# A change to a kernel

A Trainium2 kernel in raw Bass. Each change is traced through the code before it is run; then its result is given, and at the end why.

## The inputs

The reference program's inputs, by name, type and shape:

~~~text
x: float32 [8, 128, 128]
cond_1024: float32 [8, 128]
fside_Bx1x1024x16_0: float32 [8, 1, 128, 16]
L0_cond_router_W: float32 [256, 8]
L0_cond_router_bias: float32 [8]
L0_cond_w1: float32 [128, 256]
L0_cond_w3: float32 [128, 256]
L0_cond_w2: float32 [256, 128]
L0_cond_W1e: float32 [8, 128, 128]
L0_cond_W2e: float32 [8, 128, 128]
L0_ffn_router_w: float32 [8, 128]
L0_ffn_w1: float32 [128, 1536]
L0_ffn_w2: float32 [1536, 128]
L1_cond_W_z: float32 [128, 128]
L1_cond_U_z: float32 [128, 128]
L1_cond_C_z: float32 [128, 128]
L1_cond_b_z: float32 [128]
L1_cond_W_r: float32 [128, 128]
L1_cond_U_r: float32 [128, 128]
L1_cond_C_r: float32 [128, 128]
L1_cond_b_r: float32 [128]
L1_cond_W: float32 [128, 128]
L1_cond_U: float32 [128, 128]
L1_cond_C: float32 [128, 128]
L1_cond_b: float32 [128]
L1_ffn_W1: float32 [8, 128, 512]
L1_ffn_b1: float32 [8, 512]
L1_ffn_W2: float32 [8, 512, 128]
L1_ffn_b2: float32 [8, 128]
L1_ffn_gate_w: float32 [128, 8]
L1_ffn_gate_b: float32 [8]
L1_ffn_temperature: float32 []
L2_cond_W: float32 [128, 128]
L2_cond_fc_bias: float32 [128]
L2_ffn_gate_w: float32 [128, 8]
L2_ffn_gate_b: float32 [8]
L2_ffn_w1: float32 [8, 128, 512]
L2_ffn_b1: float32 [8, 512]
L2_ffn_w2: float32 [8, 512, 128]
L2_ffn_b2: float32 [8, 128]
L3_cond_Wx: float32 [128, 128]
L3_cond_Wh: float32 [128, 128]
L3_cond_b: float32 [128]
L3_ffn_P_w: float32 [64, 128]
L3_ffn_U1: float32 [12, 64]
L3_ffn_U2: float32 [12, 64]
L3_ffn_U3: float32 [12, 64]
L3_ffn_W1: float32 [12, 512, 128]
L3_ffn_W2: float32 [12, 128, 512]
L3_ffn_b2: float32 [12, 128]
~~~

## The kernel

This version passes the check below. Parts that the changes do not touch are left out, as marked.

~~~python
from contextlib import ExitStack
import concourse.bass as bass
from concourse import mybir
F32 = mybir.dt.float32
F32R = mybir.dt.float32r
ALU = mybir.AluOpType
ACT = mybir.ActivationFunctionType
AX = mybir.AxisListType
P = 128
B, T, D = 8, 128, 128
CT = 32
CHUNKS = T // CT
N = CT * B
TILES = N // P
E = 8
E3 = 12
NR3 = 3
F = 512
Q = F // P
R = 16
DA = 64
LU = E * Q // 2
# ... lines 23 to 32 left out
MID_SLOT = 12
# ... lines 34 to 42 left out
X_BODY = ["w0", "b0", "sum0", "z", "pre", "logits1", "w1", "b1", "logits0", "sum1"]
X_END = (["w0"] + [f"t{e}" for e in range(E, E3)] + ["b0", "sum0", "z", "pre", "logits1", "addr", "w1", "score", "b1"]
         + [f"t{e}" for e in range(E)] + ["dw", "sum1"])
GRU_SLOT = L0_UNITS.index(("F", 5, 0)) + 5
LATE = 3
M_PRO, M_L3 = 2, 4
U_X, Y_L3 = 2, 2 * E3 // 4
def m_l0(*name):
    return M_PRO + X_L0.index(name)
U0_L12 = U_X + len(L0_UNITS)
Y0_L12 = len(L0_DOWNS)
M_START = M_PRO + len(X_L0)
# ... lines 55 to 58 left out
def steps_l0(n):
    first, last = n - GRU_SLOT, L0_SLOTS - 1 - GRU_SLOT
    return [] if first < 0 else [first] if first < last else list(range(first, CT))
def w2_beside(l, u):
    return [E + u - 8] if l == 0 and 8 <= u < 8 + E3 - E else [u - 6] if l == 1 and 6 <= u < 6 + E else []
def at(start, n):
    return slice(start, start + n) if isinstance(start, int) else bass.ds(start, n)
def made_by_act(n):
    return sum(stream == "F" or i > 1 for stream, i, c in L0_UNITS[:n + 1])
class OwnOrder:
    def __init__(self, engine, sem):
        self.engine, self.sem, self.base, self.n = engine, sem, 0, 0
    def __call__(self, instruction):
        instruction.then_inc(self.sem, 1)
        self.n += 1
        self.engine.wait_ge(self.sem, self.base + self.n)
    def enter(self, k, per):
        self.start = self.base + self.n
        self.base, self.n = self.start + k * per, 0
    def leave(self, count, per):
        assert self.n == per, (self.n, per)
        self.base, self.n = self.start + count * per, 0
def adaln_ffn_program(nc, a, out):
    with ExitStack() as ctx:
        def sb(name, shape, dtype=F32, scope=ctx):
            return scope.enter_context(nc.sbuf_tensor(name, shape, dtype))
        def parts(name, shape):
            return sb(name + "_hi", shape, F32R), sb(name + "_lo", shape, F32R)
        def psum(name):
            return ctx.enter_context(nc.psum_tensor(name, [P, 512], F32))
        def sem(name):
            return ctx.enter_context(nc.semaphore(name))
# ... lines 91 to 121 left out
        x1 = sb("x1", [P, T * B])
        h_gru = sb("h_gru", [P, (CT + 1) * B])
# ... lines 124 to 130 left out
        zr_s = sb("zr_s", [P, 2, B])
        rh = sb("rh", [P, B])
        zh = sb("zh", [P, B])
        keep = sb("keep", [P, B])
        cand = sb("cand", [P, B])
        fresh = sb("fresh", [P, B])
        NG = TILES * NR3 * E3
# ... lines 138 to 147 left out
            gru_w = sb("gru_w", [P, 3, D], scope=early)
            gru_u = sb("gru_u", [P, 3, D], scope=early)
# ... lines 150 to 191 left out
        U = [psum("U0"), psum("U1")]
        Y = [psum("Y0"), psum("Y1")]
        M = [psum("M0"), psum("M1")]
        ZR = psum("ZR")
        HH = psum("HH")
# ... lines 197 to 206 left out
        acc_third, l0_sig, silu_done = sem("acc_third"), sem("l0_sig"), sem("silu_done")
        gru_zr, gru_gates, gru_rh = sem("gru_zr"), sem("gru_gates"), sem("gru_rh")
        gru_hh, gru_cand, gru_h = sem("gru_hh"), sem("gru_cand"), sem("gru_h")
        h_moved = sem("h_moved")
        soft_gap, soft_tanh, comb_ready = sem("soft_gap"), sem("soft_tanh"), sem("comb_ready")
# ... lines 212 to 253 left out
        FIRST, SMALL = len(first_loads), len(small_loads)
        def bank_of(exchanges, name):
            return U[0] if name == "z" else M[(M0_L12 + exchanges.index(name if name != "pre" else "z")) % 2]
        block = ctx.enter_context(nc.Block())
        @block.sync
        def _(sp):
# ... lines 260 to 273 left out
            for g, s in enumerate(("_z", "_r", "")):
                sp.dma_start(gru_w[:, g, :], a["L1_cond_W" + s]).then_inc(ld_gru, 16)
                sp.dma_start(gru_u[:, g, :], a["L1_cond_U" + s]).then_inc(ld_gru, 16)
            sp.dma_start(up[0][:, :, :], a["L1_ffn_W1"].rearrange("e d f -> d e f")).then_inc(ld_l1, 16)
            sp.dma_start(dn[0][:, :, :, :], a["L1_ffn_W2"].rearrange("e (q p) d -> p e q d", p=P)).then_inc(ld_l1, 16)
# ... lines 279 to 283 left out
            with sp.Fori(0, CHUNKS) as c:
                for i in range(TILES):
                    sp.wait_ge(y_free, Y0_L3 + c * Y_L3 + (i + 1) * E3 // 4)
                    for b in range(P // CT):
                        sp.dma_start(out[i * (P // CT) + b, bass.ds(c * CT, CT), :],
                                     acc_a[b * CT:(b + 1) * CT, i, :]).then_inc(out_done, 16)
            sp.wait_ge(out_done, CHUNKS * B * 16)
        @block.gpsimd
        def _(pool):
# ... lines 293 to 298 left out
            pool.memset(ones_row[:, :], 1.0).then_inc(consts, 1)
            pool.memset(h_gru[:, 0:B], 0.0).then_inc(consts, 1)
            pool.affine_select(out=ident[:, :], in_=ident[:, :], compare_op=ALU.not_equal, fill=1.0,
                               base=0, pattern=[[-1, P]], channel_multiplier=1).then_inc(consts, 1)
            sbv = sel_batch[:, :].rearrange("p (t b) -> p t b", b=B)
            pool.affine_select(out=sbv, in_=sbv, compare_op=ALU.not_equal, fill=1.0,
                               base=0, pattern=[[0, CT], [-1, B]], channel_multiplier=1).then_inc(consts, 1)
            rm = rank_mask[:, 0:B]
            own(pool.affine_select(out=rm, in_=rm, compare_op=ALU.is_ge, fill=0.0,
                                   base=0, pattern=[[-R, B]], channel_multiplier=1))
            pool.affine_select(out=rm, in_=rm, compare_op=ALU.is_ge, fill=0.0,
                               base=R - 1, pattern=[[R, B]], channel_multiplier=-1).then_inc(consts, 1)
            for t, n in ((earlier8, E), (earlier12, E3)):
                pool.affine_select(out=t[:, :, :], in_=t[:, :, :], compare_op=ALU.is_gt, fill=0.0,
                                   base=0, pattern=[[1, n], [-1, n]], channel_multiplier=0).then_inc(consts, 1)
            pool.wait_ge(h_moved, 2)
            own(pool.memset(sel_expert[:, :, :].bitcast(F32), 0.0))
            pool.affine_select(out=sel_expert[:, :, :], in_=sel_expert[:, :, :], compare_op=ALU.not_equal, fill=1.0,
                               base=0, pattern=[[-1, E3], [0, P]], channel_multiplier=1).then_inc(l3_consts, 1)
            def scaled_low(c, j):
                pool.wait_ge(scaled_hi, c * (E3 // 2) + j + 1)
                nc.gpsimd.tensor_tensor(out=scaled[1][:, 2 * j:2 * j + 2, :].rearrange("p e n -> p (e n)"),
                                        in0=weighted[:, j % 2, :],
                                        in1=scaled[0][:, 2 * j:2 * j + 2, :].rearrange("p e n -> p (e n)"),
                                        op=ALU.subtract).then_inc(scaled_all, 1)
            def hidden_low(c, half):
                pool.wait_ge(l3_hid_hi, 2 * c + half + 1)
                nc.gpsimd.tensor_tensor(out=hid3[1][:, half, :], in0=gated[:, half, :], in1=hid3[0][:, half, :],
                                        op=ALU.subtract).then_inc(l3_hid_all, 1)
            for j in range(E3 // 2):
                scaled_low(0, j)
            with pool.Fori(0, CHUNKS - 1) as c:
                for half in range(2):
                    hidden_low(c, half)
                for j in range(E3 // 2):
                    scaled_low(c + 1, j)
            for half in range(2):
                hidden_low(CHUNKS - 1, half)
        @block.scalar
        def _(sc):
            sc.wait_ge(m_free, M_PRO)
            nc.scalar.activation(sig_a[:, 0:T * B // P * E], score[:, 0:T * B // P * E], ACT.Sigmoid).then_inc(l0_sig, 1)
            def gru_gates_of(chunk, t):
                sc.wait_ge(gru_zr, chunk * CT + t + 1)
                zr = ZR[:, :].rearrange("p (g n) -> p g n", g=2)[:, :, at(t * B, B)]
                nc.scalar.activation(zr_s[:, :, :], zr, ACT.Tanh, scale=0.5).then_inc(gru_gates, 1)
            def gru_cand_of(chunk, t):
                sc.wait_ge(gru_hh, chunk * CT + t + 1)
                nc.scalar.activation(cand[:, :], HH[:, at(t * B, B)], ACT.Tanh).then_inc(gru_cand, 1)
            def rnn_step(chunk, t):
                step = chunk * CT + t
                sc.wait_ge(rnn_pre, step + 1)
                nc.scalar.activation(h3[:, at((step + 1) * B, B)], ZR[:, t * B:(t + 1) * B], ACT.Tanh).then_inc(rnn_h, 1)
            def hidden_l0(n):
                stream, i, k = L0_UNITS[n]
                if (stream, i) == ("C", 1):
                    return
                sc.wait_ge(u_full, U_X + n + 1)
                if (stream, i) == ("C", 0):
                    nc.scalar.activation(act[:, :], U[n % 2][:, :], ACT.Tanh, scale=0.5).then_inc(e_full, 1)
                elif stream == "C":
                    nc.scalar.activation(gated[:, n % 4, :], U[n % 2][:, :], ACT.Gelu).then_inc(ga_full, 1)
                else:
                    nc.scalar.activation(relu[:, i % 2, :], U[n % 2][:, :], ACT.Relu).then_inc(relu_done, 1)
            def square_l0(n):
                stream, i, k = L0_UNITS[n]
                if stream == "F":
                    sc.wait_ge(relu_done, k * 6 + i + 1)
                    nc.scalar.activation(gated[:, n % 4, :], relu[:, i % 2, :], ACT.Square).then_inc(ga_full, 1)
            def gru_step(step):
                gru_gates_of(step // CT, step % CT)
                gru_cand_of(step // CT, step % CT)
            def idle(*_):
                pass
            for n in range(L0_SLOTS):
                steps = steps_l0(n)
                for step in steps[:1]:
                    gru_step(step)
                if n < len(L0_UNITS):
                    hidden_l0(n)
                if 5 <= n < len(L0_UNITS) + 5 and L0_UNITS[n - 5][:2] == ("C", 5):
                    sc.wait_ge(m_free, m_l0("logits", L0_UNITS[n - 5][2]) + 1)
                    nc.scalar.activation(sig_a[:, 0:TILES * E], score[:, 0:TILES * E], ACT.Sigmoid).then_inc(l0_sig, 1)
                for step in steps[1:]:
                    gru_gates_of(step // CT, step % CT)
                if n < len(L0_UNITS):
                    square_l0(n)
                for step in steps[1:]:
                    gru_cand_of(step // CT, step % CT)
            def softmax_tanh(count, n):
                sc.wait_ge(soft_gap, count)
                nc.scalar.activation(sig_a[:, 0:n], gap[:, 0:n], ACT.Tanh, scale=0.5).then_inc(soft_tanh, 1)
            def l12(k, exchanges, steps, between):
                for l in range(2):
                    y0 = Y0_L12 + (2 * k + l) * E
                    def hidden(u):
                        sc.wait_ge(u_full, U0_L12 + (2 * k + l) * LU + u + 1)
                        sc.wait_ge(y_full, y0 + u // 2 - 1)
                        for h in range(2):
                            col = l * E * Q + 2 * u + h
                            last = nc.scalar.activation(gated[:, u % 4, h * N:(h + 1) * N], U[u % 2][:, h * N:(h + 1) * N],
                                                        ACT.Gelu, bias=b1T[:, col:col + 1])
                        last.then_inc(hid_full, 1)
# ... lines 402 to 408 left out
                    if l == 0:
# ... lines 410 to 414 left out
                        idx = M0_L12 + k * len(X_BODY) + exchanges.index("pre")
                        sc.wait_ge(m_full, idx + 1)
                        nc.scalar.activation(l2_in[:, :], bank_of(exchanges, "pre")[:, 0:N], ACT.Gelu).then_inc(m_free, 1)
                        between[1](2)
            def gru_beside(chunk):
                def step(t):
                    gru_gates_of(chunk, t)
                    gru_cand_of(chunk, t)
                def steps(l, u):
                    if l == 0 or u >= LATE:
                        step(l * LU + u)
                between = (lambda n: gru_gates_of(chunk, LU + n), lambda n: gru_cand_of(chunk, LU + n))
                return steps, between
            def rnn_beside(l, u):
                for s in (0, 1):
                    rnn_step(l, 2 * u + s)
            with sc.Fori(0, CHUNKS - 1) as k:
                nc.scalar.activation(table[:, :], inv_temp[:, :], ACT.Gelu)
                l12(k, X_BODY, *gru_beside(k + 1))
            l12(CHUNKS - 1, X_END, rnn_beside, (idle, idle))
            def l3(c, step, route_next):
                for half in range(2):
                    for s in range(8):
                        step(half * 8 + s)
                    if half == 0 and route_next:
                        softmax_tanh(2 * CHUNKS + c + 2, TILES * NR3 * E3)
                    sc.wait_ge(u_full, U0_L3 + c * 2 + half + 1)
                    sc.wait_ge(y_full, Y0_L3 + c * Y_L3)
                    nc.scalar.activation(gated[:, half, :], U[half][:, :], ACT.Gelu).then_inc(l3_hid, 1)
                    sc.wait_ge(l3_hid, 2 * c + half + 1)
                    nc.scalar.activation(hid3[0][:, half, :], gated[:, half, :], ACT.Copy).then_inc(l3_hid_hi, 1)
                for s in range(16, CT):
                    step(s)
            with sc.Fori(0, 2) as c:
                l3(c, lambda s: rnn_step(c + 2, s), True)
            l3(2, idle, True)
            l3(CHUNKS - 1, idle, False)
        @block.vector
        def _(dve):
            own = OwnOrder(dve, dve_own)
            v = nc.vector
            def tt(out, in0, in1, op):
                return v.tensor_tensor(out=out, in0=in0, in1=in1, op=op)
            def ts(out, in0, s1, op0, s2=None, op1=None):
                if op1 is None:
                    return v.tensor_scalar(out, in0, s1, None, op0)
                return v.tensor_scalar(out, in0, s1, s2, op0, op1)
            def stt(out, in0, scalar, in1, op0, op1):
                return v.scalar_tensor_tensor(out=out, in0=in0, scalar=scalar, in1=in1, op0=op0, op1=op1)
            def grp(t, g, n):
                return t[:, 0:g * n].rearrange("p (g n) -> p g n", g=g)
            def over(t, g, n):
                return t[:, 0:g].unsqueeze(2).to_broadcast([P, g, n])
            def by_tile(bank):
                return bank[:, 0:TILES * D].rearrange("p (i d) -> p i d", i=TILES)
            def rank_compare(scores, g, n, room):
                s = grp(scores, g, n)
                ca, cb = [t[:, 0:g * n * n].rearrange("p (g a b) -> p g a b", g=g, a=n) for t in room]
                other = s.unsqueeze(2).to_broadcast([P, g, n, n])
                mine = s.unsqueeze(3).to_broadcast([P, g, n, n])
                earlier = earlier8 if n == E else earlier12
                tt(ca, other, mine, ALU.is_gt)
                own(tt(cb, other, mine, ALU.is_equal))
                own(tt(cb, cb, earlier[:, :, :].unsqueeze(1).to_broadcast([P, g, n, n]), ALU.mult))
            def rank_mask_top(g, n, k, room):
                ca, cb = [t[:, 0:g * n * n].rearrange("p (g a b) -> p g a b", g=g, a=n) for t in room]
                own(tt(ca, ca, cb, ALU.add))
                own(v.tensor_reduce(out=grp(rank, g, n), in_=ca, axis=AX.X, op=ALU.add))
                own(ts(mask[:, 0:g * n], rank[:, 0:g * n], k - 0.5, ALU.is_lt))
            def top_mask(scores, g, n, k, room):
                rank_compare(scores, g, n, room)
                rank_mask_top(g, n, k, room)
            def softmax_gaps(g, n):
                own(v.tensor_reduce(out=top[:, 0:g], in_=grp(score, g, n), axis=AX.X, op=ALU.max))
                tt(grp(gap, g, n), grp(score, g, n), over(top, g, n), ALU.subtract).then_inc(soft_gap, 1)
            def softmax_terms(count, g, n):
                m = g * n
                dve.wait_ge(soft_tanh, count)
                own(ts(sig_b[:, 0:m], sig_a[:, 0:m], -1.0, ALU.mult, 1.0, ALU.add))
                own(v.reciprocal(sig_b[:, 0:m], sig_b[:, 0:m]))
                own(stt(sig_a[:, 0:m], sig_a[:, 0:m], 1.0, sig_b[:, 0:m], ALU.add, ALU.mult))
            def softmax_combine(g, n, comb_to):
                m = g * n
                own(tt(sig_a[:, 0:m], sig_a[:, 0:m], mask[:, 0:m], ALU.mult))
                own(v.tensor_reduce(out=den[:, 0:g], in_=grp(sig_a, g, n), axis=AX.X, op=ALU.add))
                own(v.reciprocal(den[:, 0:g], den[:, 0:g]))
                tt(grp(comb_to, g, n), grp(sig_a, g, n), over(den, g, n), ALU.mult).then_inc(comb_ready, 1)
            def gru_reset(chunk, t):
                step = chunk * CT + t
                h = h_gru[:, at(t * B, B)]
                dve.wait_ge(gru_gates, step + 1)
                if not isinstance(step, int) or step:
                    dve.wait_ge(gru_h, step)
                stt(rh[:, :], zr_s[:, 1, :], 1.0, h, ALU.add, ALU.mult).then_inc(gru_rh, 1)
                own(stt(zh[:, :], zr_s[:, 0, :], 1.0, h, ALU.add, ALU.mult))
                own(stt(keep[:, :], zh[:, :], -0.5, h, ALU.mult, ALU.add))
            def gru_update(chunk, t):
                dve.wait_ge(gru_cand, chunk * CT + t + 1)
                own(stt(fresh[:, :], zr_s[:, 0, :], 1.0, cand[:, :], ALU.add, ALU.mult))
                stt(h_gru[:, at((t + 1) * B, B)], fresh[:, :], 0.5, keep[:, :], ALU.mult, ALU.add).then_inc(gru_h, 1)
            for i in range(2):
                dve.wait_ge(u_full, i + 1)
                v.tensor_copy(xT.rearrange("d (t b) -> d b t", b=B)[:, 4 * i:4 * i + 4, :],
                              U[i][:, :].rearrange("d (b t) -> d b t", b=4)).then_inc(u_free, 1)
            dve.wait_ge(m_full, 1)
            own(v.tensor_copy(condT[:, :], M[0][:, 0:B]))
            v.tensor_copy(cond_tok[:, :].rearrange("d (t b) -> d t b", b=B),
                          condT[:, :].unsqueeze(1).to_broadcast([P, P // B, B])).then_inc(set_up, 1)
            own(v.tensor_copy(bc[:, :], M[0][:, B:B + 3 * E + 1]))
            v.tensor_copy(l0f_rw[:, :], M[0][:, 64:64 + E]).then_inc(m_free, 1)
            own(v.reciprocal(inv_temp[:, :], bc[:, 3 * E:]))
            v.tensor_copy(h3[:, 0:B], condT[:, :]).then_inc(set_up, 1)
            dve.wait_ge(consts, 7)
            GX = T * B // P
            SX = GX * E
            dve.wait_ge(m_full, M_PRO)
            v.tensor_copy(score[:, 0:SX], M[1][:, 0:SX]).then_inc(m_free, 1)
            def route_c():
                dve.wait_ge(l0_sig, 1)
                own(tt(grp(gap, GX, E), grp(sig_a, GX, E), bc[:, 0:E].unsqueeze(1).to_broadcast([P, GX, E]), ALU.add))
                top_mask(gap, GX, E, 2, (relu[:, 0, :], relu[:, 1, :]))
                own(tt(comb_x[:, :], sig_a[:, 0:SX], mask[:, 0:SX], ALU.mult))
                own(v.tensor_reduce(out=den[:, 0:GX], in_=grp(comb_x, GX, E), axis=AX.X, op=ALU.add))
                own(ts(okay[:, 0:GX], den[:, 0:GX], 1e-9, ALU.is_gt))
                own(ts(den[:, 0:GX], den[:, 0:GX], 1e-9, ALU.add))
                own(v.reciprocal(den[:, 0:GX], den[:, 0:GX]))
                own(tt(den[:, 0:GX], den[:, 0:GX], okay[:, 0:GX], ALU.mult))
                own(tt(grp(comb_x, GX, E), grp(comb_x, GX, E), over(den, GX, E), ALU.mult))
                own(ts(okay[:, 0:GX], okay[:, 0:GX], -0.5, ALU.mult, 0.5, ALU.add))
                own(tt(grp(mask, GX, E), grp(mask, GX, E), over(okay, GX, E), ALU.mult))
                own(tt(comb_x[:, :], comb_x[:, :], mask[:, 0:SX], ALU.add))
            def add_experts(count, bank, pieces, acc, comb, first=False, part=range(2 * TILES)):
                dve.wait_ge(y_full, count)
                for n, (col, i, e) in enumerate(pieces):
# ... lines 549 to 561 left out
            S = TILES * E
            def f_router_compare(k):
                dve.wait_ge(l0_sig, k + 1)
                rank_compare(sig_a, TILES, E, (cmp_a, cmp_b))
            def f_router_weights():
                own(tt(comb_b[:, :], sig_a[:, 0:S], mask[:, 0:S], ALU.mult))
                own(v.tensor_reduce(out=den[:, 0:TILES], in_=grp(comb_b, TILES, E), axis=AX.X, op=ALU.add))
                own(ts(den[:, 0:TILES], den[:, 0:TILES], 1e-20, ALU.add))
                own(v.reciprocal(den[:, 0:TILES], den[:, 0:TILES]))
                own(tt(grp(comb_b, TILES, E), grp(comb_b, TILES, E), over(den, TILES, E), ALU.mult))
            PAIR = [((i * 2 + e2) * D, e2, i) for e2 in range(2) for i in range(TILES)]
            def finish(n):
                stream, i, k = L0_UNITS[n]
                if (stream, i) == ("C", 0):
                    dve.wait_ge(e_full, k + 1)
                    stt(silu[:, :], act[:, :], 1.0, U[n % 2][:, :], ALU.add, ALU.mult).then_inc(silu_done, 1)
                if (stream, i) == ("C", 1):
                    dve.wait_ge(u_full, U_X + n + 1)
                    dve.wait_ge(silu_done, k + 1)
                    stt(gated[:, n % 4, :], silu[:, :], 0.5, U[n % 2][:, :], ALU.mult, ALU.mult).then_inc(gd_full, 1)
            def add_l0(n, half):
# ... lines 583 to 597 left out
                elif i == 0:
                    if half == 1:
                        add_experts(j + 1, j % 2, [(c, t, e2) for c, e2, t in PAIR], acc_b, comb_b, first=True)
                elif i == 1:
                    add_experts(j + 1, j % 2, [(c, t, 2 + e2) for c, e2, t in PAIR], acc_b, comb_b, part=part)
                elif half == 0:
                    add_experts(j + 1, j % 2, [(t * D, t, 2 + i) for t in range(TILES)], acc_b, comb_b)
            def taken_l0(*name):
                idx = m_l0(*name)
                dve.wait_ge(m_full, idx + 1)
                return M[idx % 2]
            def later_set_up():
# ... lines 610 to 619 left out
                dve.wait_ge(ld_gru, 16 * GRU_LOADS)
                ts(gru_u[:, 2, :], gru_u[:, 2, :], 0.5, ALU.mult).then_inc(set_up, 1)
            def gru_moved(k):
                dve.wait_ge(gru_h, (k + 1) * CT)
                v.tensor_copy(l1_in[:, :], h_gru[:, B:])
                v.tensor_copy(h_gru[:, 0:B], h_gru[:, CT * B:]).then_inc(h_moved, 1)
                dve.wait_ge(h_moved, k + 1)
            def take_sums(n):
# ... lines 628 to 633 left out
                for back in (4, 5):
# ... lines 635 to 637 left out
                    if back == 4 and (stream, i) == ("F", 5):
                        tt(x1[:, k * N:(k + 1) * N], xT[:, k * N:(k + 1) * N], taken_l0("f", k)[:, 0:N], ALU.add).then_inc(m_free, 1)
                    if back == 5 and (stream, i) == ("C", 5):
                        v.tensor_copy(score[:, 0:S], taken_l0("logits", k)[:, 0:S]).then_inc(m_free, 1)
            def route_f(n):
                for back in (6, 7, 8):
                    stream, i, k = L0_UNITS[n - back] if 0 <= n - back < len(L0_UNITS) else ("", 0, 0)
                    if (stream, i) == ("C", 5):
                        if back == 6:
                            f_router_compare(k + 1)
                        elif back == 7:
                            rank_mask_top(TILES, E, 2, (cmp_a, cmp_b))
                        else:
                            f_router_weights()
            def idle(*_):
                pass
            for n in range(L0_SLOTS):
# ... lines 655 to 669 left out
                for step in steps[1:]:
                    gru_update(0, step)
                if CT - 1 in steps:
                    gru_moved(0)
            def routing_scores(l, idx, bank):
                dve.wait_ge(m_full, idx + 1)
                tt(grp(score, TILES, E), grp(bank, TILES, E),
                   bc[:, (1 + l) * E:(2 + l) * E].unsqueeze(1).to_broadcast([P, TILES, E]), ALU.add).then_inc(m_free, 1)
                dve.wait_ge(m_free, idx + 1)
                if l == 0:
                    own(ts(score[:, 0:S], score[:, 0:S], inv_temp[:, 0:1], ALU.mult))
                softmax_gaps(TILES, E)
            def layer(k, exchanges, l):
                m0, y0 = M0_L12 + k * len(X_BODY), Y0_L12 + (2 * k + l) * E
                acc, comb_l, combT = ((acc_a, comb_a, combT_a), (acc_b, comb_b, combT_b))[l]
                def taken(name):
                    dve.wait_ge(m_full, m0 + exchanges.index(name) + 1)
                    return bank_of(exchanges, name)
                def add(e):
                    if e == 0:
                        dve.wait_ge(comb_ready, 2 * k + l + 1)
                    add_experts(y0 + e + 1, e % 2, [(i * D, i, e) for i in range(TILES)], acc, comb_l, e == 0)
# ... lines 692 to 705 left out
                def biases():
                    tt(acc[:, :, :], acc[:, :, :], by_tile(taken(f"b{l}")), ALU.add).then_inc(m_free, 1)
                    dve.wait_ge(m_free, m0 + exchanges.index(f"b{l}") + 1)
                def total():
                    out = (x1, x3)[l]
                    tt(out[:, at(k * N, N)], x1[:, at(k * N, N)], taken(f"sum{l}")[:, 0:N], ALU.add).then_inc(m_free, 1)
                return add, routing, total, taken, biases
            def head(c, steps, more, idx, bank, last_of=None):
# ... lines 714 to 728 left out
            def rest(k, exchanges, steps, more):
                m0 = M0_L12 + k * len(X_BODY)
                reset, update, between = steps
                for l in range(2):
# ... lines 733 to 742 left out
                    if l == 0:
# ... lines 744 to 751 left out
                        tt(z1m[:, :].rearrange("p (t b) -> p t b", b=B), taken("z")[:, 0:N].rearrange("p (t b) -> p t b", b=B),
                           rank_mask[:, 0:B].unsqueeze(1).to_broadcast([P, CT, B]), ALU.mult).then_inc(m_free, 1)
                        between[0](2)
                        between[1](2)
            def gru_beside(chunk):
                def at_step(do):
                    def steps(l, u):
                        if l == 0 or u >= LATE:
                            do(chunk, l * LU + u)
                    return steps
                between = (lambda n: gru_reset(chunk, LU + n), lambda n: gru_update(chunk, LU + n))
                return at_step(gru_reset), at_step(gru_update), between
            def next_head(k, steps, more):
                gru_moved(k + 1)
                head(k + 1, steps, more, M0_L12 + k * len(X_BODY) + X_BODY.index("logits0"), bank_of(X_BODY, "logits0"),
                     layer(k, X_BODY, 1))
# ... lines 768 to 775 left out
            GR = TILES * NR3
            def l3_gather(c):
                dve.wait_ge(rnn_h, (c + 1) * CT)
                v.tensor_copy(l3_in.rearrange("p (b t) -> p b t", b=B),
                              h3[:, at(c * N + B, N)].rearrange("p (t b) -> p b t", b=B)).then_inc(l3_ready, 1)
            def l3_residual(c):
                v.tensor_copy(x3_c.rearrange("p (b t) -> p b t", b=B),
                              x3[:, at(c * N, N)].rearrange("p (t b) -> p b t", b=B)).then_inc(l3_ready, 1)
            def l3_address(idx, bank):
                dve.wait_ge(m_full, idx + 1)
                v.tensor_copy(addr, bank[0:DA, 0:N]).then_inc(m_free, 1)
            def l3_scores(idx, bank):
                dve.wait_ge(m_full, idx + 1)
                v.tensor_copy(score[:, :], bank[:, 0:GR * E3]).then_inc(m_free, 1)
                dve.wait_ge(m_free, idx + 1)
                softmax_gaps(GR, E3)
            def l3_compare():
                rank_compare(score, GR, E3, (l3_cmp_a, l3_cmp_b))
            def l3_mask():
                rank_mask_top(GR, E3, 3, (l3_cmp_a, l3_cmp_b))
            def l3_weights(idx, bank):
                dve.wait_ge(m_full, idx + 1)
                own(v.tensor_copy(dwT[0][:, :], bank[0:E3, 0:N]))
                tt(dwT[1][:, :], bank[0:E3, 0:N], dwT[0][:, :], ALU.subtract)
                v.tensor_copy(dwT_third[:, :], bank[0:E3, N:]).then_inc(m_free, 1)
            def l3_scale(c, j):
                dve.wait_ge(b_full, c * (E3 // 2) + j + 1)
                bank = (HH, U[1])[j % 2]
                done = c * (E3 // 2) + j
                if not isinstance(c, int) or c or j >= 2:
                    dve.wait_ge(scaled_all, done - 1)
                tt(weighted[:, j % 2, :].rearrange("p (e n) -> p e n", e=2), bank[:, :].rearrange("p (e n) -> p e n", e=2),
                   l3_in.unsqueeze(1).to_broadcast([P, 2, N]), ALU.mult).then_inc(b_free, 1)
                dve.wait_ge(b_free, done + 1)
                v.tensor_copy(scaled[0][:, 2 * j:2 * j + 2, :].rearrange("p e n -> p (e n)"),
                              weighted[:, j % 2, :]).then_inc(scaled_hi, 1)
            m_last = M0_L12 + (CHUNKS - 1) * len(X_BODY)
            def take_w2(e):
                dve.wait_ge(m_full, m_last + X_END.index(f"t{e}") + 1)
                w = bank_of(X_END, f"t{e}")[:, :].rearrange("p (q d) -> p q d", q=Q)
                hi, lo = [half[:, :, e % 4, :] for half in l3_dn[e // 4]]
                own(v.tensor_copy(hi, w))
                tt(lo, w, hi, ALU.subtract).then_inc(m_free, 1)
            def beside_last(l, u):
                def exchange(name):
                    return m_last + X_END.index(name), bank_of(X_END, name)
# ... lines 822 to 850 left out
            def l3(c, route_next):
# ... lines 852 to 870 left out
                for i in range(TILES):
                    for g in range(E3 // 4):
# ... lines 873 to 883 left out
                        if route_next:
                            l3_scale(c + 1, j)
            l3(0, True)
            L3_OWN = 32
            with dve.Fori(1, CHUNKS - 1) as c:
                own.enter(c - 1, L3_OWN)
                l3(c, True)
                own.leave(CHUNKS - 2, L3_OWN)
            l3(CHUNKS - 1, False)
        @block.tensor
        def _(pe):
            def mm(out, lhsT, rhs, start=True, stop=True, shared=False):
                return nc.tensor.matmul(out, lhsT, rhs, start=start, stop=stop, skip_group_check=shared)
            def mm3(out, lhsT, rhs, first, last):
                mm(out, lhsT[0], rhs[0], first, False)
                mm(out, lhsT[1], rhs[0], False, False)
                return mm(out, lhsT[0], rhs[1], False, last)
            def tiles(t):
                return [t[:, i * P:(i + 1) * P] for i in range(TILES)]
            def wait_m(idx):
                pe.wait_ge(m_free, idx - 1)
            def transpose_tiles(bank, acc):
                for i in range(TILES):
                    last = nc.tensor.transpose(bank[:, i * P:(i + 1) * P], acc[:, i, :], ident[:, :])
                last.then_inc(m_full, 1)
# ... lines 909 to 911 left out
                for b in range(4):
                    last = nc.tensor.transpose(U[i][:, b * T:(b + 1) * T], x_in[:, 4 * i + b, :], ident[:, :])
                last.then_inc(u_full, 1)
            pe.wait_ge(ld_first, 16 * FIRST)
            mm(M[0][:, 0:B], cond[:, :], ident[0:B, 0:B])
            mm(M[0][:, B:B + 3 * E + 1], ones_row[:, 0:P], rows[:, :])
            mm(M[0][:, 64:64 + E], l0f_rw_in[:, :], ident[0:E, 0:E]).then_inc(m_full, 1)
            pe.wait_ge(u_free, U_X)
            pe.wait_ge(set_up, 1)
            for i in range(T * B // P):
                mm(M[1][:, i * E:(i + 1) * E], xT[:, i * P:(i + 1) * P], l0_rw[:, 0, :], True, False)
                last = mm(M[1][:, i * E:(i + 1) * E], cond_tok[:, :], l0_rw[:, 1, :], False, True)
            last.then_inc(m_full, 1)
            def bank_l0(*name):
                idx = m_l0(*name)
                wait_m(idx)
                return M[idx % 2]
            def later_set_up():
                pe.wait_ge(ld_small, 16 * SMALL)
                m = bank_l0("mid", 0)
                nc.tensor.transpose(m[:, 0:P], l2_v[:, :], ident[:, :])
                nc.tensor.transpose(m[:, P:2 * P], l2_w_in[:, :], ident[:, :]).then_inc(m_full, 1)
                m = bank_l0("mid", 1)
                pe.wait_ge(set_up, 2)
                mm(m[0:B, 0:3 * D], condT[:, :], gru_c[:, :], stop=False)
                mm(m[0:B, 0:3 * D], ones_row[:, 0:B], gru_b_row[:, :], start=False)
                mm(m[0:B, 3 * D:], ident[0:B, 0:B], cond[:, :], stop=False)
                mm(m[0:B, 3 * D:], ones_row[:, 0:B], fc_bias[:, :], start=False).then_inc(m_full, 1)
                m = bank_l0("mid", 2)
                mm(m[:, 0:2 * E * Q], b1_in[:, :], ident[0:2 * E * Q, 0:2 * E * Q])
                mm(m[:, 128:128 + DA], l3_p_in[:, :], ident[0:DA, 0:DA])
                mm(m[0:DA, 256:256 + NR3 * E3], l3_u_in[:, :], ident[0:NR3 * E3, 0:NR3 * E3]).then_inc(m_full, 1)
            def gru_inputs(chunk):
                for g, bank in ((0, ZR[:, 0:N]), (1, ZR[:, N:2 * N]), (2, HH[:, 0:N])):
                    mm(bank, gru_w[:, g, :], x1[:, at(chunk * N, N)], g != 1, False, True)
                    mm(bank, gru_vb[:, g * D:(g + 1) * D], sel_batch[:, :], False, False, True)
            def gru_gates_of(chunk, t):
                step = chunk * CT + t
                if not isinstance(step, int) or step:
                    pe.wait_ge(gru_h, step)
                for g in range(2):
                    last = mm(ZR[:, at(g * N + t * B, B)], gru_u[:, g, :], h_gru[:, at(t * B, B)], False, False, True)
                last.then_inc(gru_zr, 1)
            def gru_cand_of(chunk, t):
                pe.wait_ge(gru_rh, chunk * CT + t + 1)
                mm(HH[:, at(t * B, B)], gru_u[:, 2, :], rh[:, :], False, False, True).then_inc(gru_hh, 1)
            def rnn_inputs(c):
                if not isinstance(c, int) or c:
                    pe.wait_ge(rnn_h, c * CT)
                mm(ZR[:, 0:N], rnn_w[:, 0, :], x3[:, at(c * N, N)], True, False, True)
                mm(ZR[:, 0:N], rnn_b_row[:, :], ones_row[:, :], False, False, True)
            def rnn_step(c, t):
                step = c * CT + t
                if not isinstance(step, int) or step:
                    pe.wait_ge(rnn_h, step)
                mm(ZR[:, t * B:(t + 1) * B], rnn_w[:, 1, :], h3[:, at(step * B, B)], False, False, True).then_inc(rnn_pre, 1)
            def wait_hidden(n):
                stream, i, k = L0_UNITS[n]
                if (stream, i) == ("C", 0):
                    pe.wait_ge(silu_done, k + 1)
                elif (stream, i) == ("C", 1):
                    pe.wait_ge(gd_full, k + 1)
                else:
                    pe.wait_ge(ga_full, made_by_act(n))
            def project_l0(n):
                stream, i, k = L0_UNITS[n]
                if n == 0:
                    pe.wait_ge(ld_l0, 16 * L0_LOADS)
                if (stream, i, k) == ("F", 0, 0):
                    pe.wait_ge(ld_l0f, 16 * L0F_LOADS)
                if (stream, i) == ("F", 0):
                    pe.wait_ge(m_free, m_l0("c", k) + 1)
                if n >= 2:
                    wait_hidden(n - 2)
                for h in range(2):
                    if stream == "F":
                        w = l0f_up[:, (2 * i + h) * P:(2 * i + h + 1) * P]
                    elif i < 2:
                        w = l0_w13[:, i, h * P:(h + 1) * P]
# ... lines 991 to 1031 left out
            def transpose_w1(n):
                for e in [e for e in range(E3) if W1_SLOTS[e] == n]:
                    if e == 0:
                        pe.wait_ge(ld_w1, 16)
                    m = bank_l0("up", e)
                    for q in range(Q):
                        last = nc.tensor.transpose(m[:, q * P:(q + 1) * P],
                                                   stage[:, e * F + q * P:e * F + (q + 1) * P], ident[:, :])
                    last.then_inc(m_full, 1)
            def idle(*_):
                pass
            def gates_of(step):
                if step == 0:
                    pe.wait_ge(set_up, 3)
                    pe.wait_ge(m_free, m_l0("f", 0) + 1)
                    gru_inputs(0)
                gru_gates_of(0, step)
# ... lines 1049 to 1069 left out
                def bank(name):
                    wait_m(m0 + exchanges.index(name))
                    return bank_of(exchanges, name)
                def project(u):
                    if u >= 2:
                        pe.wait_ge(hid_full, h0 + u - 1)
                    for h in range(2):
                        col = (2 * u + h) % Q * P
                        last = mm(U[u % 2][:, h * N:(h + 1) * N], up[l][:, u // 2, col:col + P], x[:, :])
                    last.then_inc(u_full, 1)
                def down(e, i):
                    if i == 0:
                        pe.wait_ge(hid_full, h0 + 2 * e + 2)
                        pe.wait_ge(y_free, y0 + e - 1)
                    for q in range(Q):
                        hid = gated[:, (2 * e + q // 2) % 4, (q % 2) * N + i * P:(q % 2) * N + (i + 1) * P]
                        last = mm(Y[e % 2][:, i * D:(i + 1) * D], hid, dn[l][:, e, q, :], q == 0, q == Q - 1)
                    if i == TILES - 1:
                        last.then_inc(y_full, 1)
                def routing(u):
                    if u == 5 - l:
                        pe.wait_ge(comb_ready, 2 * k + l + 1)
                        m = bank(f"w{l}")
                        for i in range(TILES):
                            last = mm(m[0:E, i * P:(i + 1) * P], comb_l[:, i * E:(i + 1) * E], ident[:, :])
                        last.then_inc(m_full, 1)
                    if (l, u) == (1, 6):
                        biases()
                def biases():
                    pe.wait_ge(m_free, m0 + exchanges.index(f"w{l}") + 1)
                    m = bank(f"b{l}")
                    for i in range(TILES):
                        last = mm(m[:, i * D:(i + 1) * D], combT[:, i * P:(i + 1) * P], b2[l][:, :])
                    last.then_inc(m_full, 1)
                def total():
                    pe.wait_ge(y_free, y0 + E)
                    transpose_tiles(bank(f"sum{l}"), (acc_a, acc_b)[l])
                return project, down, routing, total, biases
            def logits(l, idx, bank):
                wait_m(idx)
                for i, xi in enumerate(tiles((l1_in, l2_in)[l])):
                    last = mm(bank[:, i * E:(i + 1) * E], xi, gate_w[:, l, :])
                last.then_inc(m_full, 1)
            def head(c, steps, after, idx, bank, last_of=None):
                gates, cand, _ = steps
                project = layer(c, X_BODY, 0)[0]
                pe.wait_ge(h_moved, c + 1)
                for u in range(2):
                    gates(0, u)
                    if last_of:
                        last_of[1](E - 1, u)
                    cand(0, u)
                    if u == 0:
                        logits(0, idx, bank)
# ... lines 1124 to 1127 left out
            def rest(k, exchanges, steps, after):
                m0 = M0_L12 + k * len(X_BODY)
                gates, cand, between = steps
                for l in range(2):
                    project, down, routing, total, biases = layer(k, exchanges, l)
# ... lines 1133 to 1135 left out
                    for u in range(2 - 2 * l, LU):
                        gates(l, u)
                        project(u)
                        cand(l, u)
                        if u >= 2:
                            down((u - 2) // 2, u % 2)
                        routing(u)
                        after(l, u)
                    if l == 0:
# ... lines 1145 to 1155 left out
                        pe.wait_ge(m_free, m0 + exchanges.index("sum0") + 1)
                        mm(z[:, 0:N], l2_v[:, :], x1[:, at(k * N, N)]).then_inc(m_full, 1)
                        mm(pre[:, 0:N], l2_wT[:, :], x1[:, at(k * N, N)], False, False, True)
                        between[0](2)
                        pe.wait_ge(m_free, m0 + exchanges.index("z") + 1)
                        mm(pre[:, 0:N], l2_uT[:, :], z1m[:, :], False, True, True).then_inc(m_full, 1)
                        between[1](2)
            def gru_beside(chunk):
                def at_step(do):
                    def steps(l, u):
                        if l == 0 or u >= LATE:
                            do(chunk, l * LU + u)
                    return steps
                between = (lambda n: gru_gates_of(chunk, LU + n), lambda n: gru_cand_of(chunk, LU + n))
                return at_step(gru_gates_of), at_step(gru_cand_of), between
            def next_head(k, steps, after):
                head(k + 1, steps, after, M0_L12 + k * len(X_BODY) + X_BODY.index("logits0"), bank_of(X_BODY, "logits0"),
                     layer(k, X_BODY, 1))
            pe.wait_ge(ld_l1, 16 * L12_LOADS)
            pe.wait_ge(ld_l2, 16 * L12_LOADS)
            pe.wait_ge(gru_h, CT)
            pe.wait_ge(m_free, m_l0("f", 1) + 1)
            gru_inputs(1)
            head(0, gru_beside(1), idle, M_START, M[M_START % 2])
            with pe.Fori(0, CHUNKS - 2) as k:
                rest(k, X_BODY, gru_beside(k + 1), idle)
                pe.wait_ge(gru_h, (k + 2) * CT)
                gru_inputs(k + 2)
                next_head(k, gru_beside(k + 2), idle)
            rest(CHUNKS - 2, X_BODY, gru_beside(CHUNKS - 1), idle)
            def rnn_first(l, u):
                if u == l == 0:
                    rnn_inputs(0)
                rnn_step(l, 2 * u)
            def rnn_second(l, u):
                rnn_step(l, 2 * u + 1)
            m_last = M0_L12 + (CHUNKS - 1) * len(X_BODY)
            def transpose_w2(e):
                if e == E:
                    pe.wait_ge(ld_w2, 16)
                idx, bank = m_last + X_END.index(f"t{e}"), bank_of(X_END, f"t{e}")
                wait_m(idx)
                for q in range(Q):
                    last = nc.tensor.transpose(bank[:, q * P:(q + 1) * P],
                                               stage[:, e * F + q * P:e * F + (q + 1) * P], ident[:, :])
                last.then_inc(m_full, 1)
            def between_last(n):
                if n == 1:
                    rnn_inputs(1)
            def beside_last(l, u):
                def exchange(name):
                    return m_last + X_END.index(name), bank_of(X_END, name)
                if l == 1:
                    if u == 2:
                        l3_address(0, *exchange("addr"))
                    if u == 5:
                        l3_scores(*exchange("score"))
                for e in w2_beside(l, u):
                    transpose_w2(e)
                if (l, u) == (1, 13):
                    l3_weights(0, *exchange("dw"))
            def l3_address(c, idx, bank):
                pe.wait_ge(l3_ready, 2 * c + 1)
                wait_m(idx)
                mm(bank[0:DA, 0:N], l3_pT[:, :], l3_in).then_inc(m_full, 1)
            def l3_scores(idx, bank):
                pe.wait_ge(m_free, idx)
                for i in range(TILES):
                    last = mm(bank[:, i * NR3 * E3:(i + 1) * NR3 * E3], addr[:, i * P:(i + 1) * P], l3_uT[:, :])
                last.then_inc(m_full, 1)
            def l3_weights(c, idx, bank):
                pe.wait_ge(comb_ready, 2 * CHUNKS + 1 + c)
                wait_m(idx)
                for half, r in enumerate((0, 2)):
                    for i in range(TILES):
                        w = (i * NR3 + r) * E3
                        last = mm(bank[0:E3, half * N + i * P:half * N + (i + 1) * P], comb[:, w:w + E3], ident[:, :])
                last.then_inc(m_full, 1)
            def l3_broadcast(c, j):
                if not isinstance(c, int) or c or j >= 2:
                    pe.wait_ge(b_free, c * (E3 // 2) + j - 1)
                for h in range(2):
                    for part in range(2):
                        last = mm((HH, U[1])[j % 2][:, h * N:(h + 1) * N], sel_expert[:, 2 * j + h, :], dwT[part][:, :],
                                  part == 0, part == 1)
                last.then_inc(b_full, 1)
# ... lines 1242 to 1308 left out
_INS = ["x", "cond_1024", "fside_Bx1x1024x16_0", "L0_cond_router_W", "L0_cond_router_bias", "L0_cond_w1", "L0_cond_w3",
# ... lines 1310 to 1315 left out
def kernel(**inputs):
# ... lines 1317 to 1321 left out
    for name in _INS:
        arr = np.atleast_1d(np.ascontiguousarray(inputs[name]))
        arrays[name + "_dram"] = arr
        aps[name] = nc.dram_tensor(name + "_dram", arr.shape, F32, kind="ExternalInput").ap()
    out = nc.dram_tensor("out_dram", (B, T, D), F32, kind="ExternalOutput").ap()
# ... lines 1327 to 1330 left out
~~~

## The check

Each version is built for the chip and then run in the instruction-level simulator with its race detector on. The run must end, and the outputs must be finite and agree with the reference within bounds. A version can fail by a data race, a semaphore race, a deadlock, NaN or inf, wrong values, a read of memory that it has not written, or a refusal by the build. The simulator fills memory that was never written with NaN and refuses most reads of bytes that still belong to an earlier tile.

## Change 1, to the kernel above

~~~diff
--- before.py
+++ after.py
@@ -339,12 +339,14 @@
             sc.wait_ge(m_free, M_PRO)
             nc.scalar.activation(sig_a[:, 0:T * B // P * E], score[:, 0:T * B // P * E], ACT.Sigmoid).then_inc(l0_sig, 1)
             def gru_gates_of(chunk, t):
-                sc.wait_ge(gru_zr, chunk * CT + t + 1)
-                zr = ZR[:, :].rearrange("p (g n) -> p g n", g=2)[:, :, at(t * B, B)]
-                nc.scalar.activation(zr_s[:, :, :], zr, ACT.Tanh, scale=0.5).then_inc(gru_gates, 1)
+                step = chunk * CT + t
+                sc.wait_ge(gru_zr, 2 * step + 1)
+                nc.scalar.activation(zr_s[:, 1, :], HH[:, at(t * B, B)], ACT.Tanh, scale=0.5).then_inc(gru_gates, 1)
+                sc.wait_ge(gru_zr, 2 * step + 2)
+                nc.scalar.activation(zr_s[:, 0, :], ZR[:, at(t * B, B)], ACT.Tanh, scale=0.5).then_inc(gru_gates, 1)
             def gru_cand_of(chunk, t):
                 sc.wait_ge(gru_hh, chunk * CT + t + 1)
-                nc.scalar.activation(cand[:, :], HH[:, at(t * B, B)], ACT.Tanh).then_inc(gru_cand, 1)
+                nc.scalar.activation(cand[:, :], HH[:, at(N + t * B, B)], ACT.Tanh).then_inc(gru_cand, 1)
             def rnn_step(chunk, t):
                 step = chunk * CT + t
                 sc.wait_ge(rnn_pre, step + 1)
@@ -502,10 +504,11 @@
             def gru_reset(chunk, t):
                 step = chunk * CT + t
                 h = h_gru[:, at(t * B, B)]
-                dve.wait_ge(gru_gates, step + 1)
+                dve.wait_ge(gru_gates, 2 * step + 1)
                 if not isinstance(step, int) or step:
                     dve.wait_ge(gru_h, step)
                 stt(rh[:, :], zr_s[:, 1, :], 1.0, h, ALU.add, ALU.mult).then_inc(gru_rh, 1)
+                dve.wait_ge(gru_gates, 2 * step + 2)
                 own(stt(zh[:, :], zr_s[:, 0, :], 1.0, h, ALU.add, ALU.mult))
                 own(stt(keep[:, :], zh[:, :], -0.5, h, ALU.mult, ALU.add))
             def gru_update(chunk, t):
@@ -942,19 +945,18 @@
                 mm(m[:, 128:128 + DA], l3_p_in[:, :], ident[0:DA, 0:DA])
                 mm(m[0:DA, 256:256 + NR3 * E3], l3_u_in[:, :], ident[0:NR3 * E3, 0:NR3 * E3]).then_inc(m_full, 1)
             def gru_inputs(chunk):
-                for g, bank in ((0, ZR[:, 0:N]), (1, ZR[:, N:2 * N]), (2, HH[:, 0:N])):
-                    mm(bank, gru_w[:, g, :], x1[:, at(chunk * N, N)], g != 1, False, True)
+                for g, bank in ((0, ZR[:, 0:N]), (1, HH[:, 0:N]), (2, HH[:, N:2 * N])):
+                    mm(bank, gru_w[:, g, :], x1[:, at(chunk * N, N)], g != 2, False, True)
                     mm(bank, gru_vb[:, g * D:(g + 1) * D], sel_batch[:, :], False, False, True)
             def gru_gates_of(chunk, t):
                 step = chunk * CT + t
                 if not isinstance(step, int) or step:
                     pe.wait_ge(gru_h, step)
-                for g in range(2):
-                    last = mm(ZR[:, at(g * N + t * B, B)], gru_u[:, g, :], h_gru[:, at(t * B, B)], False, False, True)
-                last.then_inc(gru_zr, 1)
+                for g in (1, 0):
+                    mm((ZR, HH)[g][:, at(t * B, B)], gru_u[:, g, :], h_gru[:, at(t * B, B)], False, False, True).then_inc(gru_zr, 1)
             def gru_cand_of(chunk, t):
                 pe.wait_ge(gru_rh, chunk * CT + t + 1)
-                mm(HH[:, at(t * B, B)], gru_u[:, 2, :], rh[:, :], False, False, True).then_inc(gru_hh, 1)
+                mm(HH[:, at(N + t * B, B)], gru_u[:, 2, :], rh[:, :], False, False, True).then_inc(gru_hh, 1)
             def rnn_inputs(c):
                 if not isinstance(c, int) or c:
                     pe.wait_ge(rnn_h, c * CT)
~~~

### Trace

1. The diff, hunk by hunk.
- Hunk 1 (ScalarE): `gru_gates_of` becomes two Tanh activations. The first reads r from `HH[:, t*B]` into `zr_s[:, 1, :]` after `gru_zr >= 2*step+1`. The second reads z from `ZR[:, t*B]` into `zr_s[:, 0, :]` after `gru_zr >= 2*step+2`. Each increments `gru_gates`. `gru_cand_of` reads `HH` at `N + t*B`.
- Hunk 2 (VectorE): `gru_reset` waits `gru_gates >= 2*step+1` before `rh`, and `>= 2*step+2` before `zh`.
- Hunk 3 (TensorE): `gru_inputs` puts z in `ZR[:, 0:N]`, r in `HH[:, 0:N]` and the candidate in `HH[:, N:2N]`, with start `g != 2`. `gru_gates_of` issues g = 1 then g = 0, each incrementing `gru_zr`. `gru_cand_of` writes `HH` at `N + t*B`.

2. Shapes. N = 32·8 = 256. `ZR` and `HH` are [128, 512] fp32, one 2 KiB bank each. At t = 0, r takes HH columns 0..7, the candidate HH 256..263 and z ZR 0..7. At t = 31 they take 248..255, 504..511 and 248..255. All are inside the tensors. The new activations read [128, 8] from PSUM and write [128, 8] of `zr_s` in SBUF, which is legal for ScalarE. No buffer is added.

3. Do the start flags lose a partial sum? The Trainium skill, "PSUM — Partial Sum Buffer", states that a starting matmul clears the written-bits of its whole bank, and that one without start adds where the bit is set and overwrites where it is clear.
- g = 0: start on ZR, writes 0..255; the bias matmul adds.
- g = 1: start on HH clears the bank and writes 0..255; the bias adds.
- g = 2: no start; columns 256..511 have clear bits, so it overwrites and sets them; the bias adds.
The step matmuls are all `False, False`, so they add onto set bits. Only one start falls on each bank per chunk, and on HH it comes before both groups. No sum is lost.

4. Weights against targets. `(ZR, HH)[g]` with `gru_u[:, g, :]`: g = 1 sends `_r` to HH 0..255, where `gru_inputs` put `gru_w[:, 1, :]`. g = 0 sends `_z` to ZR. ScalarE writes r to `zr_s[:, 1, :]`, which `rh` reads, and z to `zr_s[:, 0, :]`, which `zh` and `fresh` read. The mapping agrees on all three engines.

5. Do the counts of `gru_zr` mean what the waits assume? TensorE alone increments it, twice a step. Step 0 gives 1 (r), 2 (z); step 32 gives 65, 66; step 127 gives 255, 256. ScalarE waits 1, 2; 65, 66; 255, 256. The same PSUM page states that matmuls start and complete in program order, so 2·step+1 is the r matmul's increment. The next step's pair is held behind `pe.wait_ge(gru_h, step)`, so it cannot fill the count.

6. `gru_gates` follows the same numbers, from ScalarE alone. Can the z activation's increment supply 2·step+1? The same page calls the ScalarE queue a strict FIFO, and both activations have the same shape, with r first and z behind its own later wait. The next step's increments need `gru_h >= step+1`, which follows `zh` and so follows the wait for 2·step+2. Each value belongs to one instruction. The largest value rises from 128 to 256. The Trainium skill does not say what the largest semaphore value is; `dve_own` takes three increments per GRU step, 384 from these alone, in the passing code, so 256 lies within a range already reached.

7. Bank HH within a step: can ScalarE read while TensorE writes?
- r matmul, then ScalarE's r read after `gru_zr >= 2*step+1`.
- During that read TensorE's next GRU matmul is z, into ZR, another bank.
- The candidate matmul waits `gru_rh >= step+1`. `rh` waits `gru_gates >= 2*step+1`, the completion of the r read.
- The candidate read waits `gru_hh >= step+1`.
- The next r matmul waits `gru_h >= step+1`, which follows `gru_cand >= step+1`, the completion of the candidate read.
Every access to HH lies on one chain. The `gru_inputs` matmuls precede the r matmul of t = 0 on TensorE, so its increment covers them.

8. Bank ZR. The z read waits 2·step+2. The next write, the z matmul of step+1, waits `gru_h >= step+1`. That increment comes from `gru_update`, after `zh`, which stands behind `gru_gates >= 2*step+2` and is closed by `own`. The read is complete before the write.

9. Chunk edges. `gru_inputs(1)` follows `pe.wait_ge(gru_h, CT)`, and `gru_inputs(k + 2)` follows `gru_h >= (k+2)*CT`. By steps 7 and 8 that covers every read of both banks in the finished chunk, including the new HH upper half. After the last chunk, `rnn_inputs` uses `ZR[:, 0:N]` and `l3_broadcast` all of HH. `head` has `pe.wait_ge(h_moved, c + 1)`, and `gru_moved(k)` waits `gru_h >= (k+1)*CT`, 128 for k = 3. The call of the last head is left out. The banks are the same two, and `gru_h` = 128 still follows all GRU reads of both.

10. SBUF `zr_s`. ScalarE writes `zr_s[:, 0, :]` while VectorE may read `zr_s[:, 1, :]` for `rh`: bytes 0..31 against 32..63 of each partition, disjoint. Overwrite at step+1: the r write follows the r matmul, which follows `gru_h >= step+1`. `rh` completed before the candidate matmul, and `zh` and `fresh` were closed by `own` before the `gru_h` increment. The z write is later still. `fresh` reads z after the 2·step+2 wait, earlier on the same queue. `rh` is rewritten only after `gru_h >= step`, which follows the candidate matmul that read it.

11. Deadlock? ScalarE's second wait needs the z matmul, issued directly after the r matmul with no wait between. VectorE's second wait needs the z activation, which needs only `gru_zr`. ScalarE reaches it before `gru_cand_of`. TensorE's candidate needs `gru_rh`, which is incremented before the new VectorE wait. For step 0: `gru_zr` 1, 2; `gru_gates` 1; `gru_rh` 1; `gru_gates` 2; `gru_hh` 1; `gru_cand` 1; `gru_h` 1. The new waits add no edge beyond the old single wait, which needed both matmuls and both gates. The chain runs through.

12. Register forms. In the `Fori` loops `chunk` is a register expression and t a Python int, so `at` gives static slices; `2 * step + 1` is an expression of the form of `2 * c + half + 1`. Each engine gains one wait expression per step in a loop body. Parts of `l12`, `rest` and `head` are left out; the printed callers reach the semaphores only through the changed functions.

13. Weighing. No printed line gives a race, a lost sum or a cycle. The riskiest new access is ScalarE's read of r in bank HH, which the candidate matmul also writes. It is closed by `pe.wait_ge(gru_rh, chunk * CT + t + 1)` through `dve.wait_ge(gru_gates, 2 * step + 1)`. The remaining risks are a build limit on the added wait expressions and the detector's view of two increments in flight on one semaphore. The forecast is a pass.

Verdict before the run: it passes the check (chance of passing: 85 in 100).

### Result

The version passed the check. It also gave the right result on a Trainium2 chip.

## Why change 1 passed

A near version failed with a data race:

~~~text
PsumBankConflict: PSUM bank conflict (core 0): Activation READ(ZR) and the earlier PE WRITE(ZR) both use PSUM bank 6, partitions 0-31, and nothing orders them: the earlier instruction is PE instruction #190 and engine Activation is only synchronized with PE instructions through #189.
Prior Instruction I-5496 :  PE Matmult out=[dt.float32@ZR_set:[[512, 128], [1, 8]]] in=[dt.float32@h_gru_set:[[264, 128], [1, 8]], dt.float32@gru_u_set:[[384, 128], [1, 128]]] start_tensor_calc=False stop_tensor_calc=False tile_size=(128, 128) tile_position=(0, 0)  update:S[gru_zr]++1
[cut]
~~~

From that version to this one (the hunks that bear on the fault; one other is left out):

~~~diff
--- before.py
+++ after.py
@@ -341,12 +341,11 @@
             def gru_gates_of(chunk, t):
                 step = chunk * CT + t
-                zr = ZR[:, :].rearrange("p (g n) -> p g n", g=2)[:, :, at(t * B, B)]
                 sc.wait_ge(gru_zr, 2 * step + 1)
-                nc.scalar.activation(zr_s[:, 1, :], zr[:, 1, :], ACT.Tanh, scale=0.5).then_inc(gru_gates, 1)
+                nc.scalar.activation(zr_s[:, 1, :], HH[:, at(t * B, B)], ACT.Tanh, scale=0.5).then_inc(gru_gates, 1)
                 sc.wait_ge(gru_zr, 2 * step + 2)
-                nc.scalar.activation(zr_s[:, 0, :], zr[:, 0, :], ACT.Tanh, scale=0.5).then_inc(gru_gates, 1)
+                nc.scalar.activation(zr_s[:, 0, :], ZR[:, at(t * B, B)], ACT.Tanh, scale=0.5).then_inc(gru_gates, 1)
             def gru_cand_of(chunk, t):
                 sc.wait_ge(gru_hh, chunk * CT + t + 1)
-                nc.scalar.activation(cand[:, :], HH[:, at(t * B, B)], ACT.Tanh).then_inc(gru_cand, 1)
+                nc.scalar.activation(cand[:, :], HH[:, at(N + t * B, B)], ACT.Tanh).then_inc(gru_cand, 1)
             def rnn_step(chunk, t):
                 step = chunk * CT + t
@@ -955,8 +954,8 @@
                     pe.wait_ge(gru_h, step)
                 for g in (1, 0):
-                    mm(ZR[:, at(g * N + t * B, B)], gru_u[:, g, :], h_gru[:, at(t * B, B)], False, False, True).then_inc(gru_zr, 1)
+                    mm((ZR, HH)[g][:, at(t * B, B)], gru_u[:, g, :], h_gru[:, at(t * B, B)], False, False, True).then_inc(gru_zr, 1)
             def gru_cand_of(chunk, t):
                 pe.wait_ge(gru_rh, chunk * CT + t + 1)
-                mm(HH[:, at(t * B, B)], gru_u[:, 2, :], rh[:, :], False, False, True).then_inc(gru_hh, 1)
+                mm(HH[:, at(N + t * B, B)], gru_u[:, 2, :], rh[:, :], False, False, True).then_inc(gru_hh, 1)
             def rnn_inputs(c):
                 if not isinstance(c, int) or c:
~~~

The early read of r is the fragile place. ScalarE starts it after `sc.wait_ge(gru_zr, 2 * step + 1)`, which covers only the r matmul, while TensorE issues the z matmul with no wait between.

The deciding rule comes from the Trainium skill, "PSUM — Partial Sum Buffer": two engines must not use one bank and quadrant at once, even on disjoint columns. The message applies the same rule.

The near version sent both matmuls to `ZR[:, at(g * N + t * B, B)]` and read r from `zr[:, 1, :]`. Its message names an Activation read of ZR against I-5496, PE instruction #190, a matmul of `h_gru` and `gru_u` into ZR that increments `gru_zr`. ScalarE was synchronized only through #189. Of the two matmuls that increment `gru_zr`, `sc.wait_ge(gru_zr, 2 * step + 1)` covers the r matmul before any read of ZR in that step, so the uncovered #190 is the z matmul and the read is the read of r.

`(ZR, HH)[g][:, at(t * B, B)]` removes the overlap: r is read from HH while z is written to ZR. The next writer of HH, the candidate matmul, waits on `pe.wait_ge(gru_rh, chunk * CT + t + 1)`, and `rh` waits on `gru_gates >= 2 * step + 1`, the r read's completion.

The original kernel also kept z and r in ZR. There `last.then_inc(gru_zr, 1)` came on the second matmul, so the single read followed both.

The trace in hindsight. The forecast was right. Step 7 decided it: during the r read the next GRU matmul goes "into ZR, another bank", and `gru_rh` holds back the candidate matmul. Step 12 is false in "Each engine gains one wait expression per step": ScalarE and VectorE gain one each; TensorE gains none, only a second increment of `gru_zr`. Step 9 rested on the left-out call of the last `head`, step 12 on left-out parts of `l12`, `rest` and `head`. Step 6 inferred completion order from a FIFO queue. The pass settles both doubts of step 13 for the check: the build accepted the waits, and the detector accepted two increments per step. The chip run shows a count of 256 working.

To carry over. When one PSUM read after several matmuls is split so that part is read early, check which bank each matmul still in flight writes. Disjoint columns of the same bank do not separate a TensorE write from a ScalarE read; another bank or a wait does.
